# A change to a kernel

A Trainium2 kernel in raw Bass. Each change is traced through the code before it is run; then its result is given, and at the end why.

## The inputs

From the reference program:

~~~python
kernel_name = 'mk_conv_attn_hybrid_d2_conv_nhwc512_r4_5d5030'
~~~

The reference program's inputs, by name, type and shape:

~~~text
x: float32 [4, 16, 16, 128]
L0_conv_ln_g: float32 [128]
L0_conv_ln_b: float32 [128]
L0_conv_wq: float32 [128, 128]
L0_conv_bq: float32 [128]
L0_conv_wv: float32 [128, 128]
L0_conv_bv: float32 [128]
L0_conv_dw_w: float32 [128, 1, 7, 7]
L0_conv_dw_b: float32 [128]
L0_conv_pw_w: float32 [2, 128, 1, 1]
L0_conv_mq_w: float32 [128, 128]
L0_conv_mq_b: float32 [128]
L0_conv_mk_w: float32 [128, 128]
L0_conv_mk_b: float32 [128]
L0_conv_mv_w: float32 [128, 128]
L0_conv_mv_b: float32 [128]
L0_conv_mo_w: float32 [128, 128]
L0_conv_mo_b: float32 [128]
L0_conv_mlp_w: float32 [128, 128]
L0_conv_mlp_b: float32 [128]
L1_attn_w_qkv: float32 [384, 128]
L1_attn_w_proj: float32 [128, 128]
L1_attn_b_proj: float32 [128]
L1_ffn_Wq: float32 [512, 128]
L1_ffn_bq: float32 [512]
L1_ffn_ln_g: float32 [64]
L1_ffn_ln_b: float32 [64]
L1_ffn_keys0: float32 [64, 32]
L1_ffn_keys1: float32 [64, 32]
L1_ffn_expert_down: float32 [4096, 128]
L1_ffn_expert_up: float32 [4096, 128]
~~~

## The kernel

This version passes the check below. Parts that the changes do not touch are left out, as marked.

~~~python
from contextlib import ExitStack
import concourse.bass as bass
from concourse import mybir
ALU = mybir.AluOpType
ACT = mybir.ActivationFunctionType
X = mybir.AxisListType.X
F32 = mybir.dt.float32
F16 = mybir.dt.float16
BF16 = mybir.dt.bfloat16
U16 = mybir.dt.uint16
P = 128
B = 4
SIDE = 16
C = 128
NT = 2
N = NT * P
H = 8
DH = C // H
KS = 7
PADDED = SIDE + 6
G8 = 8
NP_ = G8 * G8
SEG = 16
# ... lines 24 to 26 left out
E = 128
LN_EPS = 1e-5
MARK = -3.0e38
LARGE = 3.0e38
# ... lines 31 to 36 stand in the diff
SLOT_SUMS = [
    (1, 1, 1, 53, -1, 8),
    (9, 9, 1, 43, -3, 4),
    (13, 13, 1, 29, -5, 2),
# ... lines 41 to 46 left out
SLOTS = 27
HC = 4
KC = HC * SLOTS
NCH = H // HC
# ... lines 51 to 57 stand in the diff
    "F6a": ["O0", "aT"],
    "F6b": ["msa"],
    "F7": ["zT", "mlp"],
    "F8": ["tT", "k1", "q1", "v1"],
    "F9a": ["route"],
# ... lines 63 to 66 left out
    "F11b": ["proj", "fT"],
}
EXPERT_JOBS = {
    "NS": ["keys"],
    "N0a": ["Q0", "Q1"],
    "N0b": ["qsT0", "S2_00", "S2_01", "qsT1", "S2_10", "S2_11", "norm"],
    "N1_0": [], "N1_1": [], "N1_2": [], "N1_3": [],
    "N2a": [], "N2b": [], "N2c": [],
# ... lines 75 to 81 stand in the diff
EXPERT_BANKS = [4, 5, 6, 7]
SLOT = ["N0a", "F5", "N0b", "A0", "F6a", "A1", "N1_0", "F6b", "N1_1", "A2", "F7", "N1_2", "F8", "N1_3", "A3", "F9a",
        "N2a", "A4", "F9b", "N2b", "F9c", "N2c", "F10", "N3a", "F11a", "N3b", "F11b", "N4", "N5", "N6"]
def schedule():
    out = [(s, 0) for s in ("A0", "A1", "A2", "A3", "NS", "A4")]
    for b in range(B + 1):
        for s in SLOT:
            image = {"N": b - 1, "F": b, "A": b + 1}[s[0]]
# ... lines 90 to 103 left out
WEIGHTS_A = [("ident", 128), ("wq", 128), ("lng", 128), ("lnb", 128), ("vecs", 8), ("pw", 2), ("refs", 2),
             ("iota", 16), ("hm", 8), ("dw", 49), ("wv2", 256), ("mq", 128), ("mk", 128), ("mv", 128),
# ... lines 106 to 109 left out
VEC = {n: i for i, n in enumerate(["lng", "lnb", "bq", "bv", "dwb", "mqb", "mkb"])}
# ... lines 111 to 116 left out
def build(nc, x_in, wa_in, wb_in, rows_in, out):
# ... lines 118 to 123 left out
    with ctx:
        def sb(name, shape, dt=F32):
            return ctx.enter_context(nc.sbuf_tensor(name, [P] + list(shape), dt))
        def sem(name):
            return ctx.enter_context(nc.semaphore(name))
# ... lines 129 to 135 stand in the diff
        ones = sb("ones", [P])
        def A(n):
            at, k = offA[n]
            return wa[:, at:at + k]
# ... lines 140 to 142 left out
        def vec(n):
            at = offA["vecs"][0] + VEC[n]
            return wa[:, at:at + 1]
        ident = A("ident")
        hm = A("hm")
        x_sb = sb("x_sb", [B, NT, C])
        stats = sb("stats", [4, NT, 6])
        mv = sb("mv", [4, NT, 2])
        veps = sb("veps", [4, NT])
        rstd = sb("rstd", [4, NT])
# ... lines 153 to 158 stand in the diff
        tanh_ = sb("tanh_", [2])
        crd = sb("crd", [3, 2])
        hatw = sb("hatw", [3, 2, SIDE])
        Wp = sb("Wp", [SIDE, SIDE])
        WTs = sb("WTs", [NT, NP_])
        ips = sb("ips", [C])
        vT = sb("vT", [2, NP_])
        khT = sb("khT", [NP_])
        vBD0 = sb("vBD0", [2, 4, 2, DH + 1])
        kBD0 = sb("kBD0", [2, H, NP_])
# ... lines 169 to 193 left out
        bias = sb("bias", [NT * H, 2, SEG])
# ... lines 195 to 199 left out
        onehot = sb("onehot", [HI * NCH * N], F16)
        OH = onehot[:, :].rearrange("p (n q v g) -> p n q v g", n=NCH * NT, q=4, v=HI)
# ... lines 202 to 209 left out
        S = early_part(4, 2 * Q).rearrange("p (t g e) -> p t g e", t=NT, g=2 * H)
# ... lines 211 to 213 left out
        nrm = sb("nrm", [NT * 2 * H])
# ... lines 215 to 223 left out
        cands = sb("cands", [2 * NT * H * CELLS])
        cand, candx = (cands[:, i * NT * H * CELLS:(i + 1) * NT * H * CELLS].rearrange(
            "p (g c) -> p g c", g=NT * H) for i in range(2))
        candm = cand
        lom = cands[:, 0:LO * NCH * N // 2].bitcast(F16).rearrange("p (l n) -> p l n", l=LO)
        c8 = sb("c8", [NT * H, 2, 8])
# ... lines 230 to 237 stand in the diff
        wn = sb("wn", [NT * H, SLOTS])
        W2 = sb("W2", [2, NCH * N], F16)
        eT = sb("eT", [3, NCH * N], U16)
        YTs = W2[:, :, :].rearrange("p s n -> p (s n)")[:, 0:2 * N].bitcast(F32)
# ... lines 242 to 258 left out
        x_loaded = [sem(f"x_loaded{b}") for b in range(B)]
        wa_loaded = sem("wa_loaded")
        wb_loaded = sem("wb_loaded")
# ... lines 262 to 268 stand in the diff
        xln_ready = sem("xln_ready")
        hatw_ready = sem("hatw_ready")
        kbd0_ready = sem("kbd0_ready")
# ... lines 272 to 307 left out
        def full(eng, job, b):
            k, n = jobs[job, b]
            eng.wait_ge(bank_full[k], n)
            return psum[k]
        def freed(ins, job, b):
            ins.then_inc(bank_free[jobs[job, b][0]], 1)
        def read_out(eng, job, b):
            k, n = jobs[job, b]
            eng.wait_ge(bank_free[k], n)
        def chained(eng, semaphore):
            count = [0]
            def link(ins):
                count[0] += 1
                ins.then_inc(semaphore, 1)
                eng.wait_ge(semaphore, count[0])
            return link
        def sampling_free(eng, b):
            if b >= 1:
                read_out(eng, "kh", b - 1)
                read_out(eng, "vh", b - 1)
            if b >= 2:
                read_out(eng, "O0", b - 2)
        def front_free(eng, b):
            if b >= 1:
                read_out(eng, "fT", b - 1)
# ... lines 333 to 338 stand in the diff
        @block.sync
        def _(sp):
            sp.dma_start(x_sb[:, 0, :, :], x_in[0]).then_inc(x_loaded[0], 16)
            sp.dma_start(wa[:, :], wa_in).then_inc(wa_loaded, 16)
# ... lines 343 to 352 left out
        def _(pe):
            def take(job, b):
                k, n = jobs[job, b]
                if n > 1:
                    pe.wait_ge(bank_free[k], n - 1)
                return psum[k]
            def done(ins, job, b):
                ins.then_inc(bank_full[jobs[job, b][0]], 1)
            def transposes(job, b, pairs):
                o = take(job, b)
                for at, src in pairs:
                    k, m = src.shape
                    last = nc.tensor.transpose(o[0:m, at:at + k], src, ident[0:k, 0:k])
                done(last, job, b)
            mm = nc.tensor.matmul
            def A0(b):
                pass
            def A1(b):
                p = b % 2
                if b == 0:
                    pe.wait_ge(wa_loaded, 16)
# ... lines 374 to 376 left out
                o = take("qimg", b)
                for s in range(NT):
                    c = slice(s * P, s * P + P)
                    mm(o[:, c], xln[:, s, :], A("wq"), start=True, stop=False)
                    last = mm(o[:, c], ones[0:1, :], bq_row[0:1, :], start=False, stop=True)
                done(last, "qimg", b)
                o = take("qT", b)
                last = mm(o[:, 0:N], A("wq"), xln[:, :, :], start=True, stop=True)
                done(last, "qT", b)
                read_out(pe, "qT", b)
# ... lines 387 to 403 stand in the diff
                p = b % 2
                pe.wait_ge(hatw_ready, b + 1)
                Wf = Wp[0:NP_, :, :].rearrange("p a b -> p (a b)")
                transposes("WT", b, [(s * NP_, Wf[:, s * P:s * P + P]) for s in range(NT)])
                read_out(pe, "WT", b)
                o = take("interp", b)
                for s in range(NT):
                    last = mm(o[0:NP_, 0:C], WTs[:, s, :], x_sb[:, b, s, :], start=(s == 0), stop=(s == NT - 1))
                done(last, "interp", b)
                read_out(pe, "interp", b)
                o = take("vT", b)
                wv2 = A("wv2").rearrange("p (u n) -> p u n", u=2)
                for u in range(2):
                    last = mm(o[:, 0:NP_], wv2[0:NP_, u, :], ips[0:NP_, u:C:2], start=(u == 0), stop=(u == 1))
                done(last, "vT", b)
            def A4(b):
# ... lines 420 to 423 left out
                o = take("kh", b)
                done(mm(o[:, 0:NP_], A("mk"), vT[:, 0, :], start=True, stop=True), "kh", b)
                o = take("vh", b)
                mm(o[:, 0:C], vT[:, :, :], A("mv"), start=True, stop=False)
                done(mm(o[:, 0:C], ones3[0:3, :], row3("mvb"), start=False, stop=True), "vh", b)
            def F5(b):
# ... lines 430 to 432 left out
                for t in range(NT):
                    o = take(f"S0_{t}", b)
                    done(mm(o[:, :], qhT[:, b % 2, t * P:t * P + P], kBD0[:, b % 2, :, :], start=True, stop=True),
# ... lines 436 to 439 left out
                E0 = A("E0")
                for j in range(2):
                    o = take(f"P0_{j}", b)
                    for i in range(2):
                        hp = 2 * j + i
                        mm(o[:, i * N:i * N + N], kBD0[:, b % 2, 2 * hp:2 * hp + 2, :], qhT[:, b % 2, :],
                           start=True, stop=False)
                        last = mm(o[:, i * N:i * N + N], E0[0:H, hp * P:hp * P + P], negMT[0:H, :],
                                  start=False, stop=True)
                    done(last, f"P0_{j}", b)
            def F6a(b):
# ... lines 451 to 453 left out
                o = take("O0", b)
                for t in range(NT):
                    for hp in range(4):
                        at = (t * H + 2 * hp) * (DH + 1)
                        last = mm(o[:, at:at + 2 * (DH + 1)], PT0[:, hp, t * P:t * P + P], vBD0[:, b % 2, hp, :, :],
                                  start=True, stop=True)
                done(last, "O0", b)
                read_out(pe, "O0", b)
                transposes("aT", b, [(t * P, att[:, t, :]) for t in range(NT)])
            def F6b(b):
                read_out(pe, "aT", b)
                o = take("msa", b)
                for t in range(NT):
                    c = slice(t * P, t * P + P)
                    mm(o[:, c], attT[:, c], A("mo"), start=True, stop=False)
                    last = mm(o[:, c], ones3[0:3, :], row3("mob"), start=False, stop=True)
                done(last, "msa", b)
            def F7(b):
# ... lines 472 to 475 left out
                o = take("mlp", b)
# ... lines 477 to 481 left out
            def F8(b):
# ... lines 483 to 497 left out
            def F9a(b):
# ... lines 499 to 518 left out
            def F10(b):
                read_out(pe, "bT", b)
                for h in range(H):
# ... lines 522 to 526 left out
                    done(last, job, b)
            def F11a(b):
                read_out(pe, "v1", b)
                o = take("O1", b)
                for h in range(H):
                    read_out(pe, f"P1_{h}", b)
                    for t in range(NT):
                        at = (t * H + h) * (DH + 1)
                        for kc in range(NT):
                            last = mm(o[:, at:at + DH + 1], PT1[:, h, kc, t * P:t * P + P], vA[:, kc, h, :],
                                      start=(kc == 0), stop=(kc == NT - 1))
                done(last, "O1", b)
                read_out(pe, "O1", b)
                transposes("a1T", b, [(t * P, att[:, t, :]) for t in range(NT)])
            def F11b(b):
                read_out(pe, "a1T", b)
                o = take("proj", b)
                for t in range(NT):
                    c = slice(t * P, t * P + P)
                    mm(o[:, c], attT[:, c], Bw("wproj"), start=True, stop=False)
                    last = mm(o[:, c], ones3[0:3, :], row3("bproj"), start=False, stop=True)
                done(last, "proj", b)
                pe.wait_ge(hat_ready[3], b + 1)
                transposes("fT", b, [(t * P, hat[:, 3, t, :]) for t in range(NT)])
            def NS(b):
                pe.wait_ge(kn_ready, 1)
                transposes("keys", b, [(0, kn[0:NK, :])])
            def N0a(b):
# ... lines 555 to 558 left out
                for t in range(NT):
                    o = take(f"Q{t}", b)
                    mm(o[:, :], fT[:, p, t * P:t * P + P], WqC[:, :], start=True, stop=False)
                    done(mm(o[:, :], ones3[0:3, :], row3("fbq"), start=False, stop=True), f"Q{t}", b)
            def N0b(b):
                if b == 0:
                    pe.wait_ge(KB_ready, 1)
                for t in range(NT):
# ... lines 567 to 569 left out
                    for j in range(2):
                        o = take(f"S2_{t}{j}", b)
                        for i in range(2):
                            last = mm(o[:, i * 256:i * 256 + 256], qsT[:, t, 2 * j + i, :], KB[:, :],
                                      start=True, stop=True)
                        done(last, f"S2_{t}{j}", b)
                pe.wait_ge(sqT_ready, NT * (b + 1))
                o = take("norm", b)
                for t in range(NT):
                    for c in range(4):
                        at = t * 2 * H + 4 * c
                        last = mm(o[:, at:at + 4], sqT[:, t, c, :], Bw("hm32"), start=True, stop=True)
                done(last, "norm", b)
            def N3a(b):
                pe.wait_ge(slots_ready, b + 1)
                for job, src in (("wT", wn[:, :, :]), ("eT", slots[:, 1, :, :])):
                    transposes(job, b, [((c * NT + t) * P,
                                         src[:, t * H + c * HC:t * H + (c + 1) * HC, :].rearrange("p h s -> p (h s)"))
                                        for c in range(NCH) for t in range(NT)])
            def N4(b):
                p = b % 2
                downR = Bw("downR").rearrange("p (l m) -> p l m", l=LO)
                for j in range(2):
                    o = take(f"I{j}", b)
                    for i in range(2):
                        last = mm(o[:, i * N:i * N + N], downR[:, 2 * j + i, :], fT[:, p, :], start=True, stop=True)
                    done(last, f"I{j}", b)
            def N5(b):
                pe.wait_ge(onehot_dve_ready, b + 1)
                pe.wait_ge(onehot_pool_ready, b + 1)
# ... lines 600 to 625 stand in the diff
            do = {"A1": A1, "A2": A2, "A3": A3, "A4": A4, "F5": F5, "F6a": F6a, "F6b": F6b, "F7": F7, "F8": F8, "F9a":
                  F9a, "F9b": F9b, "F9c": F9c, "F10": F10, "F11a": F11a, "F11b": F11b, "NS": NS, "N0a": N0a, "N0b":
                  N0b, "N3a": N3a, "N4": N4, "N5": N5, "N6": N6}
            for s, b in steps:
                if s in do:
                    do[s](b)
        @block.scalar
        def _(ac):
            fn = nc.scalar.activation
            link = chained(ac, act_chain)
            def A1(b):
                sampling_free(ac, b)
                if b == 0:
                    ac.wait_ge(wa_loaded, 16)
                    ac.wait_ge(preset, 1)
                o = full(ac, "qimg", b)
                inner = qpad[:, 3:3 + SIDE, 3:3 + SIDE]
                freed(fn(inner, o[:, 0:N].rearrange("p (a b) -> p a b", b=SIDE), ACT.Identity), "qimg", b)
                o = full(ac, "qT", b)
                freed(fn(qT[:, :].rearrange("p (c s) -> p s c", s=2),
                         o[:, 0:N].rearrange("p (s c) -> p s c", s=2), ACT.Identity, bias=vec("bq")), "qT", b)
                o = full(ac, "qhT", b)
# ... lines 648 to 655 stand in the diff
                p = b % 2
                o = full(ac, "WT", b)
                freed(fn(WTs[:, :, :], o[:, 0:NT * NP_].rearrange("p (s n) -> p s n", s=NT), ACT.Identity), "WT", b)
                o = full(ac, "interp", b)
                freed(fn(ips[0:NP_, :], o[0:NP_, 0:C], ACT.Identity), "interp", b)
                o = full(ac, "vT", b)
                freed(fn(vT[:, :, :], o[:, 0:NP_].unsqueeze(1).broadcast_to([P, 2, NP_]), ACT.Identity,
                         bias=vec("bv")), "vT", b)
            def A4(b):
                p = b % 2
                o = full(ac, "kh", b)
                freed(fn(khT[:, :], o[:, 0:NP_], ACT.Identity, bias=vec("mkb")), "kh", b)
                o = full(ac, "vh", b)
                for r in range(2):
                    q = slice(NP_ * r, NP_ * r + NP_)
                    last = fn(vBD0[q, b % 2, :, r, 0:DH],
                              o[q, 0:C].rearrange("p (a r d) -> p a r d", a=4, r=2)[:, :, r, :], ACT.Identity)
                freed(last, "vh", b)
            def F5(b):
                front_free(ac, b)
                o = full(ac, "mT", b)
                freed(fn(negMT[0:H, :], o[0:H, 0:N], ACT.Identity), "mT", b)
                for j in range(2):
                    o = full(ac, f"P0_{j}", b)
                    freed(fn(PT0[:, 2 * j:2 * j + 2, :], o[:, :].rearrange("p (i n) -> p i n", i=2), ACT.Exp),
                          f"P0_{j}", b)
            def F6a(b):
                p = b % 2
                o = full(ac, "aT", b)
                freed(fn(attT[:, :], o[:, 0:N], ACT.Identity), "aT", b)
            def F7(b):
                p = b % 2
                o = full(ac, "zT", b)
                freed(fn(zT[:, :], o[:, 0:N], ACT.Identity, bias=vec("lnb"), scale=vec("lng")), "zT", b)
                o = full(ac, "mlp", b)
                freed(fn(gl[:, :, :], o[:, 0:N].rearrange("p (t c) -> p t c", t=NT), ACT.Gelu), "mlp", b)
            def F8(b):
                p = b % 2
                o = full(ac, "tT", b)
                freed(fn(tlT[:, :], o[:, 0:N], ACT.Identity), "tT", b)
                o = full(ac, "q1", b)
                freed(fn(q1P[:, :, :], o[:, :].rearrange("p (j n) -> p j n", j=2), ACT.Identity), "q1", b)
                o = full(ac, "v1", b)
                freed(fn(vA[:, :, :, 0:DH], o[:, 0:N].rearrange("p (t h d) -> p t h d", t=NT, h=H), ACT.Identity),
                      "v1", b)
            def F9a(b):
                o = full(ac, "route", b)
                freed(fn(rts[:, :, 0:SEG], o[:, 0:N].rearrange("p (g s) -> p g s", s=SEG), ACT.Identity),
                      "route", b)
            def F10(b):
                for h in range(H):
                    o = full(ac, f"P1_{h}", b)
                    freed(fn(PT1[:, h, :, :], o[:, :].rearrange("p (k n) -> p k n", k=NT), ACT.Exp,
                             scale=DH ** -0.5), f"P1_{h}", b)
            def F11a(b):
                o = full(ac, "a1T", b)
                freed(fn(attT[:, :], o[:, 0:N], ACT.Identity), "a1T", b)
            def F11b(b):
                stored(ac, b, 2)
                o = full(ac, "fT", b)
                freed(fn(fT[:, b % 2, :], o[:, 0:N], ACT.Identity), "fT", b)
            def N0a(b):
                for t in range(NT):
                    o = full(ac, f"Q{t}", b)
                    fn(sq[:, t, :], o[:, :], ACT.Square).then_inc(sq_ready, 1)
            def N0b(b):
                g, c = Bw("fln")[:, 0:1], Bw("fln")[:, 1:2]
                for t in range(NT):
                    o = full(ac, f"qsT{t}", b)
                    freed(fn(qsT[:, t, :, :], o[:, :].rearrange("p (c n) -> p c n", c=4), ACT.Identity,
                             scale=g, bias=c), f"qsT{t}", b)
                    read_out(ac, f"qsT{t}", b)
                    fn(sqT[:, t, :, :], qsT[:, t, :, :], ACT.Square).then_inc(sqT_ready, 1)
                    for j in range(2):
                        o = full(ac, f"S2_{t}{j}", b)
                        freed(fn(S[:, t, 8 * j:8 * j + 8, :], o[:, :].rearrange("p (l e) -> p l e", e=NK),
                                 ACT.Identity), f"S2_{t}{j}", b)
# ... lines 733 to 739 stand in the diff
                fn(ab[:, :, :, :], dv[:, :, :, :], ACT.Exp).then_inc(ab_ready, 1)
            def N3a(b):
                if b >= 1:
                    ac.wait_ge(onehot_dve_ready, b)
# ... lines 744 to 746 left out
                o = full(ac, "wT", b)
                link(fn(W2[0:KC, 0, :], o[0:KC, :], ACT.Copy))
                o = full(ac, "eT", b)
# ... lines 750 to 756 stand in the diff
                        for t in range(NT):
                            src = o[:, i * N + t * P:i * N + t * P + P].rearrange("p (q g) -> p g q", q=4)
                            last = fn(act[:, t, :, :, 2 * j + i], src, ACT.Gelu)
                    freed(last, f"I{j}", b)
            def N6(b):
                o = full(ac, "Y", b)
                freed(fn(YTs[:, :], o[:, 0:N], ACT.Identity), "Y", b)
            do = {"A1": A1, "A2": A2, "A3": A3, "A4": A4, "F5": F5, "F6a": F6a, "F7": F7, "F8": F8, "F9a": F9a, "F10":
                  F10, "F11a": F11a, "F11b": F11b, "N0a": N0a, "N0b": N0b, "N2c": N2c, "N3a": N3a, "N4": N4, "N6": N6}
            for s, b in steps:
                if s in do:
                    do[s](b)
        @block.vector
        def _(dve):
            v = nc.vector
            link = chained(dve, dve_chain)
            def layernorm(k, src, b):
# ... lines 774 to 780 left out
                v.tensor_scalar(veps[:, k, :], mv[:, k, :, 1], LN_EPS, None, ALU.add).then_inc(var_ready[k], 1)
                dve.wait_ge(rstd_ready[k], b + 1)
                for t in range(NT):
                    last = v.tensor_scalar(hat[:, k, t, :], src[:, t, :], mv[:, k, t, 0:1],
                                           rstd[:, k, t:t + 1], ALU.subtract, ALU.mult)
                last.then_inc(hat_ready[k], 1)
            def A0(b):
# ... lines 788 to 800 stand in the diff
                link(v.tensor_scalar(crd[n, 1, :], crd[n, 0, :], 1.0, 4.0, ALU.add, ALU.mult))
                link(v.tensor_scalar(crd[n, 2, :], crd[n, 1, :], 1.0, 0.5 * (SIDE - 1), ALU.add, ALU.mult))
                link(v.tensor_tensor(hatw[n, 0, :, :], A("iota")[n, :].unsqueeze(1).broadcast_to([NP_, 2, SIDE]),
                                     crd[n, 2, :].unsqueeze(2).broadcast_to([NP_, 2, SIDE]), ALU.subtract))
                link(v.scalar_tensor_tensor(hatw[n, 1, :, :], hatw[n, 0, :, :], -1.0, hatw[n, 0, :, :],
                                            ALU.mult, ALU.min))
                link(v.tensor_scalar(hatw[n, 2, :, :], hatw[n, 1, :, :], 1.0, 0.0, ALU.add, ALU.max))
                v.tensor_tensor(Wp[n, :, :], hatw[n, 2, 1, :].unsqueeze(2).broadcast_to([NP_, SIDE, SIDE]),
                                hatw[n, 2, 0, :].unsqueeze(1).broadcast_to([NP_, SIDE, SIDE]),
                                ALU.mult).then_inc(hatw_ready, 1)
            def A4(b):
                p = b % 2
                read_out(dve, "kh", b)
                v.tensor_tensor(kBD0[:, b % 2, :, :], khT[:, :].unsqueeze(1).broadcast_to([P, H, NP_]),
                                hm.unsqueeze(2).broadcast_to([P, H, NP_]), ALU.mult).then_inc(kbd0_ready, 1)
            def F5(b):
                front_free(dve, b)
                for t in range(NT):
                    o = full(dve, f"S0_{t}", b)
                    freed(v.tensor_reduce(negM[:, t, :], o[:, :].rearrange("p (h k) -> p h k", h=H), X, ALU.max,
# ... lines 821 to 824 left out
            def normalize(job, k, b):
                p = b % 2
                o = full(dve, job, b)
                ov = o[:, 0:NT * H * (DH + 1)].rearrange("p (g d) -> p g d", d=DH + 1)
                link(v.reciprocal(rec[:, k, :], ov[:, :, DH]))
                freed(v.tensor_tensor(att[:, :, :].rearrange("p t (h d) -> p (t h) d", d=DH), ov[:, :, 0:DH],
                                      rec[:, k, :].unsqueeze(2).broadcast_to([P, NT * H, DH]), ALU.mult), job, b)
            def F6a(b):
                normalize("O0", 0, b)
            def F6b(b):
                o = full(dve, "msa", b)
                freed(v.tensor_tensor(z[:, :, :], o[:, 0:N].rearrange("p (t c) -> p t c", t=NT),
                                      x_sb[:, b, :, :], ALU.add), "msa", b)
                read_out(dve, "msa", b)
                layernorm(1, z[:, :, :], b)
            def F7(b):
                p = b % 2
                read_out(dve, "mlp", b)
                v.tensor_tensor(t0[:, :, :], gl[:, :, :], z[:, :, :], ALU.add).then_inc(t0_ready, 1)
                dve.wait_ge(t0_ready, b + 1)
                layernorm(2, t0[:, :, :], b)
            def F8(b):
# ... lines 847 to 849 left out
                freed(v.tensor_tensor(kE[:, :, :], o[:, :].rearrange("p (j n) -> p j n", j=2),
                                      Bw("Epat").unsqueeze(1).broadcast_to([P, 2, N]), ALU.add), "k1", b)
                read_out(dve, "k1", b)
                link(v.tensor_reduce(cent[:, :, :], kE[:, :, :].rearrange("p j (s n) -> p j s n", n=SEG), X, ALU.add))
                v.tensor_tensor(centBD[:, :, :].rearrange("p (j h) s -> p j h s", j=2),
                                cent[:, :, :].unsqueeze(2).broadcast_to([P, 2, 4, SEG]),
                                Bw("hm32").unsqueeze(1).unsqueeze(3).broadcast_to([P, 2, 4, SEG]),
                                ALU.mult).then_inc(centbd_ready, 1)
            def F9a(b):
# ... lines 859 to 865 left out
                link(v.tensor_scalar(pen[:, :, :], rtm[:, :, 0:SEG], 0.5 * MARK, HIDE, ALU.is_gt, ALU.mult))
            def F9b(b):
                for t in range(NT):
                    for i in range(4):
                        job = f"S1_{t}{i}"
                        o = full(dve, job, b)
                        freed(v.tensor_reduce(segmax[:, t * H + 2 * i:t * H + 2 * i + 2, :],
                                              o[:, :].rearrange("p (g n) -> p g n", n=SEG), X, ALU.max), job, b)
# ... lines 874 to 885 left out
            def F11b(b):
# ... lines 887 to 893 left out
            def NS(b):
# ... lines 895 to 898 left out
                link(v.tensor_tensor(ksq[k, :], keys[k, :], keys[k, :], ALU.mult))
                link(v.tensor_reduce(kss[k, 0, :], ksq[k, :].rearrange("p (a d) -> p a d", a=4), X, ALU.add))
                v.tensor_scalar(kss[k, 1, :], kss[k, 0, :], 1e-24, None, ALU.max).then_inc(kss_ready, 1)
                dve.wait_ge(kinv_ready, 1)
                v.tensor_tensor(kn[k, :].rearrange("p (a d) -> p a d", a=4),
                                keys[k, :].rearrange("p (a d) -> p a d", a=4),
                                kss[k, 2, :].unsqueeze(2).broadcast_to([NK, 4, 32]), ALU.mult).then_inc(kn_ready, 1)
                for i, (src, n) in enumerate(((Bw("Wq"), P), (rows[0:3, offR["fbq"][0]:NR], 3))):
                    sv = src.rearrange("p (h q) -> p h q", h=H)
                    link(v.tensor_reduce(wmean[0:n, i, :], sv, X, ALU.add))
                    last = v.scalar_tensor_tensor(sv, wmean[0:n, i, :].unsqueeze(2).broadcast_to([n, H, QD]),
                                                  -1.0 / QD, sv, ALU.mult, ALU.add)
# ... lines 911 to 914 left out
                r, pick = slice(0, 3), Bw("pick")
# ... lines 916 to 919 left out
                link(v.tensor_scalar(rrest[r, 1, :], rparts[r, 0, :], pick[r, 0:1], None, ALU.mult))
                link(v.scalar_tensor_tensor(rrest[r, 0, :], rparts[r, 1, :], pick[r, 1:2], rrest[r, 1, :],
                                            ALU.mult, ALU.add))
                v.scalar_tensor_tensor(rows3[r, :], rparts[r, 2, :], pick[r, 2:3], rrest[r, 0, :],
                                       ALU.mult, ALU.add).then_inc(rows3_ready, 1)
                link(v.memset(KB[:, :], 0.0))
                o = full(dve, "keys", b)
                for i in range(4):
                    q = slice(32 * i, 32 * i + 32)
# ... lines 929 to 932 left out
            def N0a(b):
                for t in range(NT):
                    dve.wait_ge(sq_ready, NT * b + t + 1)
                    link(v.tensor_reduce(ssq[:, t, 0, :], sq[:, t, :].rearrange("p (h q) -> p h q", h=H), X, ALU.add))
                    v.tensor_scalar(ssq[:, t, 1, :], ssq[:, t, 0, :], 1.0 / QD, LN_EPS, ALU.mult,
                                    ALU.add).then_inc(qvar_ready, 1)
                for t in range(NT):
                    dve.wait_ge(qrstd_ready, NT * b + t + 1)
                    o = full(dve, f"Q{t}", b)
                    freed(v.tensor_tensor(qn[:, t, :].rearrange("p (h q) -> p h q", h=H),
                                          o[:, :].rearrange("p (h q) -> p h q", h=H),
                                          qrstd[:, t, :].unsqueeze(2).broadcast_to([P, H, QD]), ALU.mult),
# ... lines 945 to 947 left out
            def top_keys(b, i):
                t, half = i // 2, i % 2
                lists = slice(8 * half, 8 * half + 8)
# ... lines 951 to 964 left out
                    v.max_index(it[:, g, 0:8], vt[:, g, 0:8], sv[:, g, :])
                    last = v.max_index(it[:, g, 8:16], vt[:, g, 8:16], sx[:, g, :])
                return last
# ... lines 968 to 978 stand in the diff
                dve.wait_ge(inv_ready, b + 1)
                dve.wait_ge(i16_ready, b + 1)
                v.tensor_tensor(v16[:, :, :, :].rearrange("p g a k -> p (g a) k"),
                                vraw[:, :, :, :].rearrange("p g a k -> p (g a) k"),
                                inv[:, :].unsqueeze(2).broadcast_to([P, NT * 2 * H, TOP]),
                                ALU.mult).then_inc(v16_ready, 1)
                dve.wait_ge(v16_ready, b + 1)
                for i0, r, c, at in CELL_BLOCKS:
                    last = v.tensor_tensor(cand[:, :, at:at + r * c].rearrange("p g (r c) -> p g r c", r=r),
                                           v16[:, :, 0, i0:i0 + r].unsqueeze(3).broadcast_to([P, NT * H, r, c]),
                                           v16[:, :, 1, 0:c].unsqueeze(2).broadcast_to([P, NT * H, r, c]), ALU.add)
# ... lines 990 to 1003 left out
            def N2c(b):
                dve.wait_ge(we_ready, b + 1)
                n = NT * H * CELLS
                if b >= 1:
                    dve.wait_ge(slots_ready, b)
                link(v.scalar_tensor_tensor(
                    wem[:, :, :, :].rearrange("p a g c -> p a (g c)"),
                    candm[:, :, :].rearrange("p g c -> p (g c)").unsqueeze(1).broadcast_to([P, 2, n]), MARK,
                    we[:, :, :, :].rearrange("p a g c -> p a (g c)"), ALU.is_equal, ALU.mult))
                link(v.tensor_reduce(zs[:, 0, :], wem[:, 0, :, :], X, ALU.add))
                link(v.reciprocal(zs[:, 1, :], zs[:, 0, :]))
# ... lines 1015 to 1021 stand in the diff
                                ALU.bitwise_and).then_inc(eT_ready, 1)
                o = full(dve, "wT", b)
                dve.wait_ge(act_chain, b + 1)
                freed(v.tensor_tensor(W2[0:KC, 1, :], o[0:KC, :], W2[0:KC, 0, :], ALU.subtract), "wT", b)
                dve.wait_ge(eT_ready, b + 1)
                for lo in range(LO):
                    last = v.tensor_scalar(lom[0:KC, lo, :], eT[0:KC, 1, :], float(lo), None, ALU.is_equal)
                link(last)
                read_out(dve, "wT", b)
                for lo in range(LO):
# ... lines 1032 to 1038 stand in the diff
                read_out(dve, "I0", b)
                read_out(dve, "I1", b)
# ... lines 1041 to 1053 stand in the diff
                o = full(dve, "YT", b)
                ins = v.tensor_tensor(outs[:, :, :], o[:, 0:N].rearrange("p (t c) -> p t c", t=NT),
                                      t1[:, p, :, :], ALU.add)
# ... lines 1057 to 1063 stand in the diff
            for s, b in steps:
                if s in do:
                    do[s](b)
        @block.gpsimd
        def _(pool):
            g_ = nc.gpsimd
            link = chained(pool, pool_chain)
            g_.memset(mhalf[:, :], -0.5)
            g_.memset(ones[:, :], 1.0)
            g_.memset(qpad[:, :, :], 0.0)
            g_.memset(rts[:, :, :], LARGE)
            g_.memset(bias[:, :, :, :], 0.0)
            g_.memset(ones3[:, :], 1.0)
            link(g_.memset(vBD0[:, :, :, :, :], 0.0))
            for r in range(2):
                link(g_.memset(vBD0[NP_ * r:NP_ * r + NP_, :, :, r, DH:DH + 1], 1.0))
            g_.memset(vA[:, :, :, DH:DH + 1], 1.0).then_inc(preset, 1)
            pool.wait_ge(preset, 1)
            def inverse_root(k, b):
                p = b % 2
                pool.wait_ge(var_ready[k], b + 1)
                g_.tensor_tensor(rstd[:, k, :], veps[:, k, :], mhalf[:, 0:NT], ALU.pow)\
                    .then_inc(rstd_ready[k], 1)
            def A0(b):
                sampling_free(pool, b)
                inverse_root(0, b)
                if b == 0:
                    pool.wait_ge(wa_loaded, 16)
                pool.wait_ge(hat_ready[0], b + 1)
                link(g_.tensor_tensor(xg[:, :, :], hat[:, 0, :, :],
# ... lines 1094 to 1099 stand in the diff
                inverse_root(2, b)
            def F8(b):
                front_free(pool, b)
                read_out(pool, "k1", b)
                g_.tensor_tensor(kBD1[:, :, :].rearrange("p (j h) n -> p j h n", j=2),
                                 kE[:, :, :].unsqueeze(2).broadcast_to([P, 2, 4, N]),
                                 Bw("hm32").unsqueeze(1).unsqueeze(3).broadcast_to([P, 2, 4, N]),
                                 ALU.mult).then_inc(kbd1_ready, 1)
            def F11b(b):
                inverse_root(3, b)
            def NS(b):
                k = slice(0, NK)
                pool.wait_ge(kss_ready, 1)
                g_.tensor_tensor(kss[k, 2, :], kss[k, 1, :], mhalf[k, 0:4], ALU.pow).then_inc(kinv_ready, 1)
                pool.wait_ge(wb_loaded, 16)
                qm = Bw("qmask")
                for q in range(4):
                    last = g_.tensor_scalar(upM[:, q, :, :].rearrange("p l c -> p (l c)"), Bw("upR"), qm[:, q:q + 1],
                                            None, ALU.mult)
                last.then_inc(upM_ready, 1)
            def N0a(b):
# ... lines 1121 to 1135 stand in the diff
                for s, (src, ready, op) in enumerate(((ab, ab_ready, ALU.mult), (if_, if_ready, ALU.add))):
                    pool.wait_ge(ready, b + 1)
                    for i0, r, c, at in CELL_BLOCKS:
                        last = g_.tensor_tensor(
                            we[:, s, :, at:at + r * c].rearrange("p g (r c) -> p g r c", r=r),
                            src[:, :, 0, i0:i0 + r].unsqueeze(3).broadcast_to([P, NT * H, r, c]),
                            src[:, :, 1, 0:c].unsqueeze(2).broadcast_to([P, NT * H, r, c]), op)
# ... lines 1143 to 1149 left out
                for at, c, step, n in SLOT_COPIES:
                    g_.tensor_copy(dst[:, :, at:at + n], src[:, :, c:c + step * (n - 1) + 1:step])
                for at, c, step, c2, step2, n in SLOT_SUMS:
                    end = c2 + step2 * (n - 1) - 1
                    last = g_.tensor_tensor(dst[:, :, at:at + n], src[:, :, c:c + n], src[:, :, c2:end:step2], ALU.add)
                link(last)
                g_.tensor_tensor(wn[:, :, :], slots[:, 0, :, :],
                                 zs[:, 2, :].unsqueeze(2).broadcast_to([P, NT * H, SLOTS]), ALU.mult)\
# ... lines 1158 to 1169 stand in the diff
                    do[s](b)
def kernel(**inputs):
    import numpy as np
# ... lines 1173 to 1176 left out
    def bc(v, n=P):
        return np.broadcast_to(v.reshape(1, -1), (n, v.size))
# ... lines 1179 to 1183 left out
    pos = np.arange(NP_)
    ref = ((np.arange(G8, dtype=f) + f(0.5)) * f(2.0 / G8) - f(1.0)).astype(f)
    heads = (ch[:, None] // DH == np.arange(H)[None, :]).astype(f)
    col0 = np.arange(H * NP_)
    E0 = (np.arange(P)[:, None] == (col0 // NP_)[None, :]).astype(f)
# ... lines 1189 to 1191 left out
    quarter = (ch[:, None] // HI == np.arange(4)[None, :]).astype(f) / f(W_SCALE)
# ... lines 1193 to 1197 left out
    downR = np.broadcast_to(down.reshape(HI, LO, C).transpose(2, 1, 0)[:, :, None, :], (C, LO, 4, HI))
    upR = np.broadcast_to(up.reshape(1, HI, LO * C), (4, HI, LO * C))
    k0, k1 = a["L1_ffn_keys0"], a["L1_ffn_keys1"]
    A = {"ident": np.eye(P, dtype=f), "wq": a["L0_conv_wq"], "lng": bc(a["L0_conv_ln_g"]),
         "lnb": bc(a["L0_conv_ln_b"]), "vecs": vecs, "pw": a["L0_conv_pw_w"].reshape(2, C)[::-1].T,
         "refs": pad(np.stack([ref[pos % G8], ref[pos // G8]], axis=1)), "iota": bc(np.arange(SIDE, dtype=f)),
         "hm": heads, "dw": a["L0_conv_dw_w"].reshape(C, KS * KS),
         "wv2": pad(wv.reshape(2, NP_, C).transpose(1, 0, 2).reshape(NP_, 2 * C)),
# ... lines 1206 to 1215 left out
    arrays = {
        "x": np.ascontiguousarray(a["x"].reshape(B, NT, P, C).transpose(0, 2, 1, 3)),
        "wa": np.ascontiguousarray(np.concatenate([A[n] for n, _ in WEIGHTS_A], axis=1)),
# ... lines 1219 to 1229 left out
~~~

## The check

Each version is built for the chip and then run in the instruction-level simulator with its race detector on. The run must end, and the outputs must be finite and agree with the reference within bounds. A version can fail by a data race, a semaphore race, a deadlock, NaN or inf, wrong values, a read of memory that it has not written, or a refusal by the build. The simulator fills memory that was never written with NaN and refuses most reads of bytes that still belong to an earlier tile.

## Change 1, to the kernel above

~~~diff
--- before.py
+++ after.py
@@ -31,6 +31,8 @@
 HIDE = -1.0e30
 LO = 4
 HI = E // LO
+CONV_DVE = 3
+POOL_HI = 3
 W_SCALE = 2.0 ** 15
 CELL_BLOCKS = [(0, 1, 16, 0), (1, 1, 8, 16), (2, 2, 5, 24), (4, 4, 3, 34), (8, 8, 1, 46)]
 CELLS = 54
@@ -51,7 +53,7 @@
 FRONT_JOBS = {
     "A0": [],
     "A1": ["qimg", "qT", "qhT"],
-    "A2": ["conv", "offs"],
+    "A2": ["offs"],
     "A3": ["WT", "interp", "vT"],
     "A4": ["kh", "vh"],
     "F5": ["S0_0", "S0_1", "mT", "P0_0", "P0_1"],
@@ -75,7 +77,7 @@
     "N3a": ["wT", "eT"],
     "N3b": [],
     "N4": ["I0", "I1"],
-    "N5": ["G00", "G01", "G10", "G11"],
+    "N5": ["G0", "G1"],
     "N6": ["Y", "YT"],
 }
 FRONT_BANKS = [0, 1, 2, 3]
@@ -129,7 +131,6 @@
         wa = sb("wa", [NA])
         wb = sb("wb", [NB])
         bq_row = sb("bq_row", [C])
-        diag = sb("diag", [KS * KS, P])
         KB = sb("KB", [2 * 2 * NK])
         upM = sb("upM", [4, LO, C])
         mhalf = sb("mhalf", [2 * NT * H])
@@ -153,6 +154,8 @@
         hat = sb("hat", [4, NT, C])
         xln = sb("xln", [NT, C])
         qpad = sb("qpad", [PADDED, PADDED])
+        taps = sb("taps", [NP_, KS, KS])
+        conv = sb("conv", [NP_])
         qT = sb("qT", [N])
         qhT = sb("qhT", [2, N])
         osb = sb("osb", [NP_])
@@ -230,8 +233,8 @@
         weights = sb("weights", [LO * NCH * N])
         we = weights[:, 0:2 * NT * H * CELLS].rearrange("p (a g c) -> p a g c", a=2, g=NT * H)
         R = weights[:, :].bitcast(F16).rearrange("p (s l n) -> p s l n", s=2, l=LO)
-        masked = sb("masked", [NT * 32 * 2 * 4 * LO])
-        prod = masked[:, :].rearrange("p (t g s e) -> p t g s e", t=NT, g=32, s=2)
+        masked = sb("masked", [2 * NT * H * CELLS])
+        prod = masked[:, 0:NT * 32 * 4 * LO].rearrange("p (t g e) -> p t g e", t=NT, g=32)
         wem = masked[:, 0:2 * NT * H * CELLS].rearrange("p (a g c) -> p a g c", a=2, g=NT * H)
         zs = sb("zs", [3, NT * H])
         slots = sb("slots", [2, NT * H, SLOTS])
@@ -262,7 +265,9 @@
         bq_loaded = sem("bq_loaded")
         rows_loaded = sem("rows_loaded")
         preset = sem("preset")
-        diag_ready = sem("diag_ready")
+        taps_pool_ready = sem("taps_pool_ready")
+        conv_ready = sem("conv_ready")
+        osb_ready = sem("osb_ready")
         var_ready = [sem(f"var_ready{k}") for k in range(4)]
         rstd_ready = [sem(f"rstd_ready{k}") for k in range(4)]
         hat_ready = [sem(f"hat_ready{k}") for k in range(4)]
@@ -333,6 +338,17 @@
         def stored(eng, b, back):
             if b >= back:
                 eng.wait_ge(out_stored, 16 * (b - back + 1))
+        def conv_rows(eng, first, last):
+            dw = A("dw").rearrange("p (a b) -> p a b", a=KS)
+            tv = taps[:, :, :, :].rearrange("p (y x) a b -> p y x a b", y=G8)
+            for ky in range(first, last):
+                for kx in range(0, KS, 2):
+                    n = min(2, KS - kx)
+                    q = qpad[:, ky:ky + 15:2, kx:kx + 16].rearrange("p y (x r) -> p y x r", r=2)[:, :, :, 0:n]
+                    ins = eng.tensor_tensor(tv[:, :, :, ky, kx:kx + n], q,
+                                            dw[:, ky, kx:kx + n].unsqueeze(1).unsqueeze(1).broadcast_to(
+                                                [P, G8, G8, n]), ALU.mult)
+            return ins
         def hi_view(e):
             return e[0:KC, 2, :].rearrange("p (n q g) -> p n q g", n=NCH * NT, q=4)
         block = ctx.enter_context(nc.Block())
@@ -387,17 +403,7 @@
                 o = take("qhT", b)
                 done(mm(o[:, 0:N], A("mq"), qT[:, :], start=True, stop=True), "qhT", b)
             def A2(b):
-                p = b % 2
-                if b == 0:
-                    pe.wait_ge(diag_ready, 1)
-                read_out(pe, "qimg", b)
-                o = take("conv", b)
-                for tap in range(KS * KS):
-                    ky, kx = tap // KS, tap % KS
-                    last = mm(o[:, 0:NP_], diag[:, tap, :], qpad[:, ky:ky + 15:2, kx:kx + 15:2],
-                              start=(tap == 0), stop=(tap == KS * KS - 1))
-                done(last, "conv", b)
-                read_out(pe, "conv", b)
+                pe.wait_ge(osb_ready, b + 1)
                 o = take("offs", b)
                 done(mm(o[0:NP_, 0:2], osb[:, :], A("pw"), start=True, stop=True), "offs", b)
             def A3(b):
@@ -600,26 +606,24 @@
                 OHv = OH[0:KC, :, :, :, :].rearrange("p n q v g -> p n g (q v)")
                 Rv = R[0:KC, :, :, :].rearrange("p s l (c t q g) -> p c t g s q l", c=NCH, t=NT, g=32)
                 for t in range(NT):
-                    for j in range(2):
-                        o = take(f"G{t}{j}", b)
-                        for g in range(16):
-                            for c in range(NCH):
-                                last = mm(o[:, g * 32:g * 32 + 32], OHv[:, c * NT + t, 16 * j + g], Rv[:, c, t, 16 * j + g],
-                                          start=(c == 0), stop=(c == NCH - 1))
-                        done(last, f"G{t}{j}", b)
+                    o = take(f"G{t}", b)
+                    for g in range(32):
+                        for c in range(NCH):
+                            for s in range(2):
+                                last = mm(o[:, g * 16:g * 16 + 16], OHv[:, c * NT + t, g], Rv[:, c, t, g, s],
+                                          start=(c == 0 and s == 0), stop=(c == NCH - 1 and s == 1))
+                    done(last, f"G{t}", b)
             def N6(b):
                 if b == 0:
                     pe.wait_ge(upM_ready, 1)
                 for t in range(NT):
-                    for j in range(2):
-                        read_out(pe, f"G{t}{j}", b)
+                    read_out(pe, f"G{t}", b)
                 o = take("Y", b)
                 ov = o[:, 0:N].rearrange("p (t q g) -> p t q g", t=NT, q=4)
                 for q in range(4):
                     for lo in range(LO):
-                        for s in range(2):
-                            last = mm(ov[:, :, q, :], upM[:, q, lo, :], prod[:, :, :, s, q * LO + lo],
-                                      start=(lo == 0 and s == 0), stop=(lo == LO - 1 and s == 1))
+                        last = mm(ov[:, :, q, :], upM[:, q, lo, :], prod[:, :, :, q * LO + lo],
+                                  start=(lo == 0), stop=(lo == LO - 1))
                 done(last, "Y", b)
                 read_out(pe, "Y", b)
                 transposes("YT", b, [(t * P, YTs[:, t * P:t * P + P]) for t in range(NT)])
@@ -648,8 +652,8 @@
                 freed(fn(qhT[:, b % 2, :], o[:, 0:N], ACT.Identity, bias=vec("mqb")), "qhT", b)
             def A2(b):
                 p = b % 2
-                o = full(ac, "conv", b)
-                freed(fn(osb[:, :], o[:, 0:NP_], ACT.Gelu, bias=vec("dwb")), "conv", b)
+                ac.wait_ge(conv_ready, b + 1)
+                fn(osb[:, :], conv[:, :], ACT.Gelu, bias=vec("dwb")).then_inc(osb_ready, 1)
                 o = full(ac, "offs", b)
                 freed(fn(tanh_[0:NP_, :], o[0:NP_, 0:2], ACT.Tanh), "offs", b)
             def A3(b):
@@ -733,7 +737,7 @@
             def N2c(b):
                 p = b % 2
                 if b >= 1:
-                    read_out(ac, "G11", b - 1)
+                    read_out(ac, "G1", b - 1)
                 ac.wait_ge(i16_ready, b + 1)
                 fn(if_[:, :, :, :], i16[:, :, :, :], ACT.Copy).then_inc(if_ready, 1)
                 ac.wait_ge(dv_ready, b + 1)
@@ -750,7 +754,7 @@
                 freed(fn(eT[0:KC, 0, :], o[0:KC, :], ACT.Copy), "eT", b)
             def N4(b):
                 if b >= 1:
-                    read_out(ac, "G11", b - 1)
+                    read_out(ac, "G1", b - 1)
                 for j in range(2):
                     o = full(ac, f"I{j}", b)
                     for i in range(2):
@@ -788,13 +792,15 @@
                 sampling_free(dve, b)
                 dve.wait_ge(x_loaded[b], 16)
                 layernorm(0, x_sb[:, b, :, :], b)
+            def A2(b):
                 if b == 0:
                     dve.wait_ge(wa_loaded, 16)
-                    v.tensor_tensor(diag[:, :, :], ident.unsqueeze(1).broadcast_to([P, KS * KS, P]),
-                                    A("dw").unsqueeze(2).broadcast_to([P, KS * KS, P]),
-                                    ALU.mult).then_inc(diag_ready, 1)
+                read_out(dve, "qimg", b)
+                link(conv_rows(v, 0, CONV_DVE))
+                dve.wait_ge(taps_pool_ready, b + 1)
+                v.tensor_reduce(conv[:, :], taps[:, :, :, :].rearrange("p n a b -> p n (a b)"), X,
+                                ALU.add).then_inc(conv_ready, 1)
             def A3(b):
-                p = b % 2
                 n = slice(0, NP_)
                 read_out(dve, "offs", b)
                 link(v.tensor_tensor(crd[n, 0, :], tanh_[n, :], A("refs")[n, :], ALU.add))
@@ -968,11 +974,11 @@
             def N1_0(b):
                 top_keys(b, 0)
             def N1_1(b):
+                o = full(dve, "norm", b)
+                freed(v.tensor_scalar(nrm[:, :], o[:, 0:NT * 2 * H], 1e-24, None, ALU.max), "norm", b)
                 top_keys(b, 1)
             def N1_2(b):
                 top_keys(b, 2)
-                o = full(dve, "norm", b)
-                freed(v.tensor_scalar(nrm[:, :], o[:, 0:NT * 2 * H], 1e-24, None, ALU.max), "norm", b)
             def N1_3(b):
                 top_keys(b, 3).then_inc(i16_ready, 1)
             def N2a(b):
@@ -1015,7 +1021,7 @@
                 v.tensor_scalar(zs[:, 2, :], zs[:, 1, :], W_SCALE, None, ALU.mult).then_inc(wem_ready, 1)
             def N3a(b):
                 if b >= 1:
-                    full(dve, "G11", b - 1)
+                    full(dve, "G1", b - 1)
                 read_out(dve, "eT", b)
                 v.tensor_scalar(eT[0:KC, 1, :], eT[0:KC, 0, :], LO - 1, None, ALU.bitwise_and)
                 v.tensor_scalar(eT[0:KC, 2, :], eT[0:KC, 0, :], E - LO, None,
@@ -1032,7 +1038,7 @@
                     v.tensor_tensor(R[0:KC, :, lo, :], W2[0:KC, :, :],
                                     lom[0:KC, lo, :].unsqueeze(1).broadcast_to([KC, 2, NCH * N]), ALU.mult)
             def N3b(b):
-                for hi in range(HI // 4, HI):
+                for hi in range(POOL_HI, HI):
                     last = v.tensor_scalar(OH[0:KC, :, :, hi, :], hi_view(eT), float(LO * hi), None, ALU.is_equal)
                 last.then_inc(onehot_dve_ready, 1)
             def N5(b):
@@ -1041,13 +1047,10 @@
                 if b >= 1:
                     full(dve, "Y", b - 1)
                 for t in range(NT):
-                    for j in range(2):
-                        g = slice(16 * j, 16 * j + 16)
-                        o = full(dve, f"G{t}{j}", b)
-                        freed(v.tensor_tensor(
-                            prod[:, t, g, :, :], o[:, :].rearrange("p (g s e) -> p g s e", g=16, s=2),
-                            act[:, t, g, :, :].rearrange("p g q l -> p g (q l)").unsqueeze(2).broadcast_to(
-                                [P, 16, 2, 16]), ALU.mult), f"G{t}{j}", b)
+                    o = full(dve, f"G{t}", b)
+                    freed(v.tensor_tensor(
+                        prod[:, t, :, :], o[:, :].rearrange("p (g e) -> p g e", g=32),
+                        act[:, t, :, :, :].rearrange("p g q l -> p g (q l)"), ALU.mult), f"G{t}", b)
             def N6(b):
                 p = b % 2
                 stored(dve, b, 1)
@@ -1057,7 +1060,7 @@
                 freed(ins, "YT", b)
                 read_out(dve, "YT", b)
                 v.engine_nop().then_inc(out_ready, 1)
-            do = {"A0": A0, "A3": A3, "A4": A4, "F5": F5, "F6a": F6a, "F6b": F6b, "F7": F7, "F8": F8, "F9a": F9a,
+            do = {"A0": A0, "A2": A2, "A3": A3, "A4": A4, "F5": F5, "F6a": F6a, "F6b": F6b, "F7": F7, "F8": F8, "F9a": F9a,
                   "F9b": F9b, "F9c": F9c, "F11a": F11a, "F11b": F11b, "NS": NS, "N0a": N0a, "N0b": N0b, "N1_0": N1_0,
                   "N1_1": N1_1, "N1_2": N1_2, "N1_3": N1_3, "N2a": N2a, "N2b": N2b, "N2c": N2c, "N3a": N3a, "N3b":
                   N3b, "N5": N5, "N6": N6}
@@ -1094,6 +1097,13 @@
                                       A("lng").unsqueeze(1).broadcast_to([P, NT, C]), ALU.mult))
                 g_.tensor_tensor(xln[:, :, :], xg[:, :, :],
                                  A("lnb").unsqueeze(1).broadcast_to([P, NT, C]), ALU.add).then_inc(xln_ready, 1)
+            def A2(b):
+                if b == 0:
+                    pool.wait_ge(wa_loaded, 16)
+                read_out(pool, "qimg", b)
+                if b >= 1:
+                    pool.wait_ge(conv_ready, b)
+                conv_rows(g_, CONV_DVE, KS).then_inc(taps_pool_ready, 1)
             def F6b(b):
                 inverse_root(1, b)
             def F7(b):
@@ -1121,15 +1131,15 @@
                 for t in range(NT):
                     pool.wait_ge(qvar_ready, NT * b + t + 1)
                     g_.tensor_tensor(qrstd[:, t, :], ssq[:, t, 1, :], mhalf[:, 0:H], ALU.pow).then_inc(qrstd_ready, 1)
-            def N1_2(b):
+            def N1_1(b):
                 read_out(pool, "norm", b)
                 g_.tensor_tensor(inv[:, :], nrm[:, :], mhalf[:, :], ALU.pow).then_inc(inv_ready, 1)
             def N2c(b):
                 p = b % 2
                 pool.wait_ge(v16_ready, b + 1)
                 if b >= 1:
-                    full(pool, "G11", b - 1)
-                    read_out(pool, "G11", b - 1)
+                    full(pool, "G1", b - 1)
+                    read_out(pool, "G1", b - 1)
                 vv = v16[:, :, :, :].rearrange("p g a k -> p (g a) k")
                 g_.tensor_tensor(dv[:, :, :, :].rearrange("p g a k -> p (g a) k"), vv,
                                  vv[:, :, 0:1].broadcast_to([P, 2 * NT * H, TOP]), ALU.subtract).then_inc(dv_ready, 1)
@@ -1158,12 +1168,12 @@
                     .then_inc(slots_ready, 1)
             def N3b(b):
                 if b >= 1:
-                    full(pool, "G11", b - 1)
+                    full(pool, "G1", b - 1)
                 pool.wait_ge(eT_ready, b + 1)
-                for hi in range(0, HI // 4):
+                for hi in range(0, POOL_HI):
                     last = g_.tensor_scalar(OH[0:KC, :, :, hi, :], hi_view(eT), float(LO * hi), None, ALU.is_equal)
                 last.then_inc(onehot_pool_ready, 1)
-            do = {"A0": A0, "F6b": F6b, "F7": F7, "F8": F8, "F11b": F11b, "NS": NS, "N0a": N0a, "N1_2": N1_2, "N2c":
+            do = {"A0": A0, "A2": A2, "F6b": F6b, "F7": F7, "F8": F8, "F11b": F11b, "NS": NS, "N0a": N0a, "N1_1": N1_1, "N2c":
                   N2c, "N3b": N3b}
             for s, b in steps:
                 if s in do:
~~~

### Trace

**Step 1, inventory in diff order.**
- Constants: `CONV_DVE = 3` and `POOL_HI = 3` appear.
- Jobs: "conv" leaves A2; four G jobs become "G0", "G1".
- Buffers: `diag` goes; `taps` [64,7,7] and `conv` [64] come; `masked` shrinks and `prod` loses its s axis.
- Semaphores: `diag_ready` goes; `taps_pool_ready`, `conv_ready`, `osb_ready` come.
- Helper `conv_rows`.
- PE: A2 keeps only "offs"; N5 accumulates over s; N6 drops s.
- Scalar: A2 reads `conv`; G11 waits become G1.
- DVE: `diag` build leaves A0; new A2; `norm` read moves from N1_2 to N1_1; N3b starts at 3; N5 is rewritten.
- Pool: new A2; `inv` moves to N1_1; N3b covers 0 to 2.

**Step 2, space.** `diag` took 49*128*4 = 25088 bytes per partition. `taps` takes 64*49*4 = 12544 and `conv` 256. `masked` falls from 2048 to 2*2*8*54 = 1728 words. The total shrinks.

**Step 3, indices of `conv_rows`.** `for kx in range(0, KS, 2)` gives kx 0, 2, 4, 6 with n 2, 2, 2, 1, so seven columns are written once each. At ky=0, kx=0 the rows are 0,2,..,14 and columns 0..15, split as 2x+r. At ky=3, kx=4 the rows are 3..17 and columns 4..19. At ky=6, kx=6 the rows are 6..20 and columns 6..21, inside `PADDED` 22. Element (y,x,r) is qpad[ky+2y, kx+2x+r], the sample the old matmul took as `qpad[:, ky:ky+15:2, kx:kx+15:2]`. The weight `dw[:, ky, kx:kx+n]` is tap ky*7+kx, per channel partition, as `diag` had it. Output, q and broadcast each have three free dims (8, 8, n), the same rank as the `cand` sums. All operands are float32 in SBUF, so Pool may use them.

**Step 4, are all taps written before the reduce?** DVE writes ky 0..2 with 12 instructions, and `link` waits on the last; VectorE's queue is strict FIFO, so the earlier eleven are done. Pool writes ky 3..6 with 16 instructions, and the last increments `taps_pool_ready`. Each Q7 core keeps its own 16 partitions and takes instructions in order; completion needs all eight cores, so the last completion covers the earlier ones. `dve.wait_ge(taps_pool_ready, b + 1)` then guards the reduce. The reduce reads 49 contiguous words per position: a full, written buffer.

**Step 5, first reads at b=0.** Does anyone read `qpad` before its border is zeroed? Pool zeroes it ahead of `preset`; scalar A1 waits `preset`, writes the inner square and frees "qimg"; both DVE and Pool do `read_out(..., "qimg", b)`. `A("dw")` is covered by `wa_loaded` waits in both A2 functions. DVE lost the `wa_loaded` wait in A0, but A3's `A("refs")` comes after A2, whose wait stands first; the prelude order A0, A1, A2, A3, NS, A4 confirms it. The visible part of A0 uses only `x_sb`.

**Step 6, reuse in the next image.** For `qpad`: scalar A1(1) overwrites it. Scalar A2(0) has already waited `conv_ready` >= 1, which follows the DVE reduce, which follows `taps_pool_ready` >= 1. Both readers are therefore ordered ahead. Pool rows of `taps`: `pool.wait_ge(conv_ready, b)` holds Pool A2(1) until reduce 0 is done; at b=3 it needs 3. DVE rows: reduce and next writes share one FIFO engine, with linked instructions of A3 between them. For `conv`: DVE A3(b-1) waits "offs" to be read out, which follows `osb_ready`, which is the Gelu that read `conv`. For `osb`: scalar A2(b-1) waited `full("offs")`, so the matmul reading it finished. Each new counter has one incrementing engine, one increment per image.

**Step 7, can the PE's new wait cycle?** PE A2(b) waits osb_ready, from scalar A2, from conv_ready, from DVE A2, from Pool A2 and "qimg". In SLOT the order is N0b, A0, F6a, A1, N1_0, F6b, N1_1, A2. Everything DVE needs from PE before A2 (S2, "norm", "O0" and "msa" among them) is issued by PE earlier. Pool first does F6b, whose `var_ready[1]` DVE supplies in F6b, then N1_1, whose "norm" DVE N1_1 frees before DVE A2. No edge points back from a later step.

**Step 8, the moved `norm`.** PE fills "norm" at the end of N0b; DVE N1_1 reads it earlier than before. `nrm` is overwritten in image b after N2a(b-1) waited `inv_ready`, which is the Pool read of the old `nrm`. `inv` is rewritten by Pool after "norm" b is freed, an in-order DVE completion later than N2a(b-1)'s read. Both uses close.

**Step 9, banks.** The allocation lines are left out, so rotation cannot be recomputed. `take` waits for the previous user's free, and in the printed code G0 and G1 are freed in N5 itself. Fewer jobs change counts, not the rule. No printed line still names "conv" as a job or "G11".

**Step 10, N5 sums.** For t=0, g=0 the columns are 0..15; g=16 gives 256..271; g=31 gives 496..511, which fills one 2 KiB bank. Order for each g is (c0,s0) start, (c0,s1), (c1,s0), (c1,s1) stop. The Trainium skill's PSUM page says a starting matmul clears the bank's bits, not its data, and that only one group may be open. Group g ends before g+1 begins, so earlier columns stand. `Rv[:, c, t, g, s]` is (q,l), 16 columns; `OHv` gives 128 output partitions. PSUM now holds high plus low, and multiplication by `act` distributes over that sum.

**Step 11, N5 reader and N6.** `prod[:, t, :, :]`, the PSUM view and `act` are all [128,32,16]. N6 reads `prod[:, :, :, q*LO+lo]`, e from 0 to 15, shape (2,32) into `ov[:, :, q, :]`; start at lo=0, stop at lo=3, one group per q. PE waits for both G0 and G1 frees. `wem` overwrites `prod` at N2c(b), after DVE N6(b-1) waited "YT", behind the Y matmuls. `wem` needs all 1728 words and `masked` has them. No printed line views more.

**Step 12, G1 waits and the one-hot split.** `full("G1", b-1)` is PE's last N5 matmul, completed in program order, so R and OH are free. `read_out("G1", b-1)` follows the DVE read of G0 as well, so `act` is free for scalar N4. hi 0..2 on Pool and 3..31 on DVE cover 32 values once, and PE waits both ready semaphores.

**Step 13, weighing.** No fault was found. The riskiest new access is the next write of `qpad` while Pool may still read it, closed by `ac.wait_ge(conv_ready, b + 1)` behind `dve.wait_ge(taps_pool_ready, b + 1)`. What remains is the omitted bank allocation and other omitted users of the renamed jobs. The forecast is a pass.

Verdict before the run: it passes the check (chance of passing: 90 in 100).

### Result

The version passed the check.

## Why change 1 passed

A near version failed with a data race:

~~~text
RaceCondition: Single-core race (core 0)
READ(taps) without proper synchronization with prior op WRITE(taps) which is DVE instruction #8, but this READ is only synchronized with DVE instructions through #7.
Prior Instruction I-2744 : DVE TensorTensor wait:S[bank_free0]>=1 out=[dt.float32@taps_set:[[3136, 128], [49, 64], [1, 2]]] in=[dt.float32@qpad_set:[[484, 128], [44, 8], [1, 16]], dt.float32@wa_set+548:[[2005, 128], [0, 8], [0, 8], [1, 2]]] op=AluOpType.mult 
[cut]
~~~

From that version to this one:

~~~diff
--- before.py
+++ after.py
@@ -797,5 +797,5 @@
                     dve.wait_ge(wa_loaded, 16)
                 read_out(dve, "qimg", b)
-                conv_rows(v, 0, CONV_DVE)
+                link(conv_rows(v, 0, CONV_DVE))
                 dve.wait_ge(taps_pool_ready, b + 1)
                 v.tensor_reduce(conv[:, :], taps[:, :, :, :].rearrange("p n a b -> p n (a b)"), X,
~~~

The easiest place to break is the new DVE `A2`. Twelve `conv_rows` instructions write rows 0 to 2 of `taps`, and a `tensor_reduce` on the same engine then reads all 49 taps.

`dve.wait_ge(taps_pool_ready, b + 1)` covers only Pool's sixteen writes. The DVE's own writes are covered by `link(conv_rows(v, 0, CONV_DVE))`: `link` increments the chain semaphore on the last of the twelve and waits for that count. In-order completion on the queue brings in the other eleven.

The near version differs only in lacking this `link`. Its message names a DVE `TensorTensor` writing `taps` from `qpad` and `wa`, with `wait:S[bank_free0]>=1`. That is likely the first of the twelve, since the wait for "qimg" stands before them. The READ, likely the reduce, is "only synchronized with DVE instructions through #7", while that write is #8.

The deciding rule comes from the message: program order on the DVE does not synchronize a read with an earlier write. The Trainium skill's VectorE page agrees that the DRAIN does not make a same-engine read-after-write safe.

Pool's next writes wait on `conv_ready`, which the reduce increments, so the previous image is read first.

The trace in hindsight. The forecast was right. Step 4 decided it: it quotes `link`, counts twelve DVE and sixteen Pool writes, and closes the reduce on both waits.

Step 10 is false where it says that "only one group may be open": the PSUM page bars two open groups in one bank and quadrant from both using `first_mm`, and gives idioms for sharing. The order in N5 is sound anyway, since each g finishes before the next begins.

Step 13 ranked the rewrite of `qpad` as riskiest; the near run broke at the read of `taps`.

Step 9 rested on the left-out bank allocation, and step 5 spoke only of the visible part of `A0`. The pass settles both for the checker; no chip run is shown.

To carry over. When a matmul chain is replaced by VectorE writes into a buffer that a VectorE reduce then reads, check that a semaphore wait that covers the last of the engine's own writes, or an explicit drain, stands before the reduce, besides the wait for the other engine's share.
